# A change to a kernel

A Trainium2 kernel in raw Bass. Each change is traced through the code before it is run; then its result is given, and at the end why.

## The inputs

From the reference program:

~~~python
kernel_name = 'mk_conv_attn_hybrid_d2_conv_nhwc128_r4_65f8a1'
~~~

The reference program's inputs, by name, type and shape:

~~~text
x: float32 [8, 16, 16, 32]
L0_conv_w_in: float32 [32, 32]
L0_conv_b_in: float32 [32]
L0_conv_dw_w: float32 [3, 3, 1, 32]
L0_conv_dw_b: float32 [32]
L0_conv_ln_g: float32 [32]
L0_conv_ln_b: float32 [32]
L0_conv_w_off: float32 [32, 144]
L0_conv_b_off: float32 [144]
L0_conv_w_msk: float32 [32, 72]
L0_conv_b_msk: float32 [72]
L0_conv_w_out: float32 [32, 32]
L0_conv_b_out: float32 [32]
L1_ffn_router_w: float32 [32, 8]
L1_ffn_router_b: float32 [8]
L1_ffn_expert_w: float32 [8, 32, 32]
L1_ffn_expert_b: float32 [8, 32]
~~~

## The kernel

This version passes the check below. Parts that the changes do not touch are left out, as marked.

~~~python
from contextlib import ExitStack
import concourse.bass as bass
from concourse import mybir
F32 = mybir.dt.float32
I32 = mybir.dt.int32
ALU = mybir.AluOpType
ACT = mybir.ActivationFunctionType
AX = mybir.AxisListType.X
NI, H, W, C = 8, 16, 16, 32
P = NI * H
G, GC = 8, 4
K = 3
NP = K * K
NOFF, NMSK = 2 * NP * G, NP * G
NPROJ = NOFF + NMSK
PAD = 2 * NI
D = K
TW = 2 * K - 1
CHUNKS = ((0, 4), (4, 8), (12, 4))
MAXG = 8 * G
SLOTS = 5
HALVES = 2
GA = 2
GI = NI // GA
GT = GI * HALVES
NT = NI * HALVES
NE = 8
GN_EPS, CONV_EPS, LN_EPS = 1e-5, 1e-6, 1e-5
SCORE_BOUND = float(C)
MAGIC = 1597463007.0
OUT_OF_RACE = -1e30
WARM = (6, 6, 1, 2, 2, 5, 14, 3, 0, 0, 9, 7, 0, 4, 3, 1, 5)
def bcast(ap, dim, n):
    shape = list(ap.shape)
    return ap.unsqueeze(dim).to_broadcast(shape[:dim] + [n] + shape[dim:])
def window(x0, nx):
    spans = [(s, max(0, -s - x0), min(nx, W - s - x0)) for s in range(1 - K, K)]
    return sorted(spans, key=lambda t: (t[2] - t[1] != nx, t[0]))
def hybrid_block(nc, a, out):
    with ExitStack() as ctx:
        def sb(name, shape, dt=F32):
            return ctx.enter_context(nc.sbuf_tensor(name, shape, dt))
        def sem(name):
            return ctx.enter_context(nc.semaphore(name))
# ... lines 45 to 57 left out
        ident = wide_ident[:, PAD:PAD + P]
# ... lines 59 to 81 left out
        expert_b_bd = sb("expert_b_bd", [GT * NE, GT, C])
# ... lines 83 to 135 left out
        probs = image_all[:, 0:H // 2, :].rearrange("p y j -> p (y j)").rearrange(
            "p (n h s) -> p n h s", n=NI, h=HALVES)
        att_d = sb("att_d", [P, NT])
        attT = sb("attT", [P, GA, HALVES * P])
        att_r = sb("att_r", [P, NT])
        tok2 = sb("tok2", [P, NT, C])
        tok2_ln = sb("tok2_ln", [P, NT, C])
        ln2T = sb("ln2T", [P, GA, HALVES, P])
        lsame = sb("lsame", [P, NT, NE])
        first = sb("first", [P, NT, NE])
        second = sb("second", [P, NT, NE])
        l_rest = sb("l_rest", [P, NT, NE])
        top = sb("top", [P, 6, NT])
        gate = sb("gate", [P, NT, NE])
        gateT = sb("gateT", [GT * NE, GA, P])
        gated = image_flat[:, NI * HALVES * HALVES * P:].rearrange(
            "p (a n h e c) -> p a n h e c", a=GA, n=GI, h=HALVES, e=NE)
        last_sum = sb("last_sum", [P, 2, HALVES, C])
        result = sb("result", [P, NT, C])
        nw = sb("nw", [P, 2, GT])
        ps = ctx.enter_context(nc.psum_tensor("ps", [P, 8, 512], F32))
        image_dram = nc.dram_tensor("image_dram", [P, W * C], F32).ap()
        x_in, vec_in, w_in_in, b_in_in, proj_in, tok_in, late_in, img_stored, img_spread, stored = (
            sem(n) for n in ("x_in", "vec_in", "w_in_in", "b_in_in", "proj_in", "tok_in", "late_in",
                             "img_stored", "img_spread", "stored"))
        pool_step, step, table_step = sem("pool_step"), sem("step"), sem("table_step")
        ones_ready, consts, w_in_ready, proj_w_ready, x_tok_ready, late_ready, y_weights_ready, x_weights_ready = (
            sem(n) for n in ("ones_ready", "consts", "w_in_ready", "proj_w_ready", "x_tok_ready", "late_ready",
                             "y_weights_ready", "x_weights_ready"))
        (vec_T, x_mean, x_var, xT_done, conv_done, x_proj_done, conv_T, proj_done, images_done, flag_sum,
         taps_used, sampT_done, conv_out, lnT_done, scores_done, pv_done, att_done, ln2T_done, logits_done,
         gateT_done, experts_done, mixed) = (
            sem(n) for n in ("vec_T", "x_mean", "x_var", "xT_done", "conv_done", "x_proj_done", "conv_T",
                             "proj_done", "images_done", "flag_sum", "taps_used", "sampT_done", "conv_out",
                             "lnT_done", "scores_done", "pv_done", "att_done", "ln2T_done", "logits_done", "gateT_done",
                             "experts_done", "mixed"))
        (x_squared, gn_std_ready, conv_squared, conv_std_ready, x_proj_ready, gT_ready, probs_ready, abs_ready,
         hats_ready, over_ready, sampT_ready, tok_squared, tok_std_ready, lnT_ready, exp_done, attT_ready, ln2T_ready,
         tok2_squared, tok2_std_ready, gap_exp, gateT_ready, copied) = (
            sem(n) for n in ("x_squared", "gn_std_ready", "conv_squared", "conv_std_ready", "x_proj_ready",
                             "gT_ready", "probs_ready", "abs_ready", "hats_ready", "over_ready", "sampT_ready",
                             "tok_squared", "tok_std_ready", "lnT_ready", "exp_done", "attT_ready", "ln2T_ready",
                             "tok2_squared", "tok2_std_ready", "gap_exp", "gateT_ready", "copied"))
        (seg_ready, conv_w_ready, x_summed, x_centred, x_sqsummed, x_normed, xnT_ready, conv_summed, conv_normed,
         logits_read, over_added, flag_ready, taps_ready, samp_ready, tok_centred, tok_summed, tok_normed,
         tok2_centred, tok2_summed, tok2_normed, gap_ready, gate_ready, gated_ready, result_ready) = (
            sem(n) for n in ("seg_ready", "conv_w_ready", "x_summed", "x_centred", "x_sqsummed", "x_normed",
                             "xnT_ready", "conv_summed", "conv_normed", "logits_read", "over_added",
                             "flag_ready", "taps_ready", "samp_ready", "tok_centred", "tok_summed",
                             "tok_normed", "tok2_centred", "tok2_summed", "tok2_normed", "gap_ready",
                             "gate_ready", "gated_ready", "result_ready"))
        block = ctx.enter_context(nc.Block())
        def pbank(b, n=512, at=0):
            return ps[:, b, at:at + n]
        proj_ps = ps[:, :, :].rearrange("p b (t j) -> p (b t) j", t=2)
        CHUNK_SLOT = (12, 4, 0)
        IMG0 = 3
        ACC = (2, 0, 1)
        CONV_OUT = PV = 3
        SCORE = (5, 6)
        EXPERT = (7, 0, 5, 6)
        ROW_OF = (0, 1, 2, 5, 8)
        ORDER = ((4, 3, 2, 1, 0), (0, 1, 4, 2, 3), (4, 0, 1, 2, 3))
        IMAGE_ORDER = (3, 4, 2, 1, 0)
        def part(buf, ch, per, pattern, **sizes):
            x0, nx = CHUNKS[ch]
            return buf[:, per * x0 * G:per * (x0 + nx) * G].rearrange(pattern, **sizes)
        def hat_of(ch):
            return part(hat, ch, 2 * NP * D, "p (s d j) -> p s d j", s=2 * NP, d=D)
        def weight_views(ch):
            n = CHUNKS[ch][1] * G
            return (my[:, ch % 2, 0:D * NP * n].rearrange("p (d s j) -> p d s j", d=D, s=NP),
                    coef[:, ch % 2, 0:D * K * TW * n].rearrange("p (r t j) -> p r t j", r=D * K, t=TW),
                    side1[:, ch % 2, 0:D * K * D * n].rearrange("p (r t j) -> p r t j", r=D * K, t=D),
                    side2[:, ch % 2, 0:D * K * n].rearrange("p (r j) -> p r j", r=D * K))
        def y_weights(engine, ch):
            return engine.tensor_tensor(weight_views(ch)[0], bcast(part(prob, ch, NP, "p (s j) -> p s j", s=NP), 1, D),
                                        hat_of(ch)[:, NP:2 * NP, :, :].rearrange("p s d j -> p d s j"), ALU.mult)
        def x_weights(engine, ch, dy):
            weight, rows, s1, s2 = weight_views(ch)
            hats = hat_of(ch)
            def pair(kx, d0, d1):
                return (bcast(weight[:, dy, kx * K:(kx + 1) * K, :], 2, d1 - d0),
                        hats[:, kx * K:(kx + 1) * K, d0:d1, :])
            r = slice(dy * K, (dy + 1) * K)
            engine.tensor_tensor(rows[:, r, 0:3, :], *pair(0, 0, 3), ALU.mult)
            engine.tensor_tensor(s1[:, r, :, :], *pair(1, 0, 3), ALU.mult)
            engine.tensor_tensor(rows[:, r, 3:5, :], *pair(2, 1, 3), ALU.mult)
            return engine.tensor_tensor(s2[:, r, :].unsqueeze(2), *pair(2, 0, 1), ALU.mult)
        def tokens_of(t, ga, h, q2):
            return t.rearrange("n y (b q) c -> q (y b) n c", q=4)[2 * h + q2, :, ga * GI:(ga + 1) * GI, :]
        def store(engine, ga, h):
            for q2 in range(2):
                engine.dma_start(tokens_of(out, ga, h, q2),
                                 result[64 * q2:64 * q2 + 64, ga * GT + h * GI:ga * GT + (h + 1) * GI, :]
                                 ).then_inc(stored, 16)
        @block.sync
        def _(sp):
            sp.dma_start(x_rows[:, :], a["x"].rearrange("n y x c -> y n (x c)")).then_inc(x_in, 16)
            sp.dma_start(vec_rows[0:NP, :, :], bcast(a["dw_w"].rearrange("y x o c -> (y x o) c"), 1, 4)).then_inc(vec_in, 16)
            sp.dma_start(w_in4[:, :], a["w_in"].unsqueeze(0).to_broadcast([4, C, C])).then_inc(w_in_in, 16)
            sp.dma_start(proj_raw[0:96, 0:NOFF], a["w_off"].unsqueeze(0).to_broadcast([3, C, NOFF])).then_inc(proj_in, 16)
            sp.dma_start(proj_raw[0:96, NOFF:NPROJ], a["w_msk"].unsqueeze(0).to_broadcast([3, C, NMSK])).then_inc(proj_in, 16)
            sp.dma_start(b_in_row[:, :], a["b_in"].unsqueeze(0)).then_inc(b_in_in, 16)
            sp.dma_start(proj_raw[96:97, 0:NOFF], a["b_off"].unsqueeze(0)).then_inc(proj_in, 16)
            sp.dma_start(proj_raw[96:97, NOFF:NPROJ], a["b_msk"].unsqueeze(0)).then_inc(proj_in, 16)
            sp.dma_start(b_out_all[:, :], a["b_out"].unsqueeze(0).to_broadcast([P, C])).then_inc(tok_in, 16)
            for ga in range(GA):
                for h in range(HALVES):
                    for q2 in range(2):
                        sp.dma_start(x_tok[64 * q2:64 * q2 + 64, ga, h, :, :],
                                     tokens_of(a["x"], ga, h, q2)).then_inc(tok_in, 16)
            for q in range(4):
                sp.dma_start(expert4[q * C:(q + 1) * C, :, :],
                             a["expert_w"].rearrange("e d c -> d e c")).then_inc(late_in, 16)
            sp.dma_start(expert_b8[:, :], a["expert_b"].unsqueeze(0).to_broadcast([GT, NE, C])).then_inc(late_in, 16)
            sp.dma_start(router4[:, :], a["router_w"].unsqueeze(0).to_broadcast([4, C, NE])).then_inc(late_in, 16)
            sp.dma_start(w_out4[:, :], a["w_out"].unsqueeze(0).to_broadcast([4, C, C])).then_inc(late_in, 16)
            sp.dma_start(router_b_row[:, :], a["router_b"].unsqueeze(0)).then_inc(late_in, 16)
            sp.wait_ge(flag_ready, 1)
            far = sp.value_load(flag[0:1, 0:1], min_val=0, max_val=1)
            with sp.If(far > 0):
                sp.wait_ge(x_proj_ready, 1)
                sp.dma_start(image_dram, x_proj[:, :]).then_inc(img_stored, 16)
                sp.wait_ge(img_stored, 16)
                sp.wait_ge(taps_used, len(CHUNKS) * TW)
                for n in range(NI):
                    sp.dma_start(image_all[n:P:NI, :, :],
                                 image_dram[n:P:NI, :].unsqueeze(0).to_broadcast([H, H, W * C])
                                 ).then_inc(img_spread, 16)
            sp.wait_ge(copied, 1)
            store(sp, 0, 0)
            store(sp, 0, 1)
            sp.wait_ge(result_ready, 1)
            store(sp, 1, 0)
            sp.wait_ge(stored, GA * 4 * 16)
        @block.gpsimd
        def _(g):
            count = [0]
            def then(ins):
                count[0] += 1
                ins.then_inc(pool_step, 1)
                g.wait_ge(pool_step, count[0])
            def where(view, pattern, base, mult, op, fill):
                return g.affine_select(out=view, in_=view, compare_op=op, fill=fill, base=base,
                                       pattern=pattern, channel_multiplier=mult)
            g.memset(ones[:, :], 1.0).then_inc(ones_ready, 1)
            then(g.memset(wide_ident[:, :], 0.0))
            where(wide_ident[:, :], [[-1, P + 2 * PAD]], PAD, 1, ALU.not_equal, 1.0).then_inc(consts, 1)
            g.memset(eps[:, 0:1], GN_EPS)
            g.memset(eps[:, 1:2], CONV_EPS)
            g.memset(neg_bound[:, :], -SCORE_BOUND)
            g.memset(minus_one[:, :], -1.0)
            g.memset(conv_w[:, :, :, :], 0.0).then_inc(consts, 1)
            g.memset(xnT[:, :, :, :], 0.0).then_inc(consts, 1)
            then(g.memset(quad_mask[:, :], 1.0))
            then(where(quad_mask[:, :], [[-32, 4]], 0, 1, ALU.is_ge, 0.0))
            then(where(quad_mask[:, :], [[32, 4]], 31, -1, ALU.is_ge, 0.0))
            g.wait_ge(w_in_in, 16)
            g.tensor_tensor(w_in_bd[:, :, :], bcast(w_in4[:, :], 1, 4), bcast(quad_mask[:, :], 2, C),
                            ALU.mult).then_inc(w_in_ready, 1)
            then(g.memset(gT[:, 5, :], 0.0))
            g.memset(gT[96:97, :, :], 1.0).then_inc(consts, 1)
            g.wait_ge(consts, 4)
            then(g.tensor_tensor(proj_mask[:, :], quad_mask[0:97, 0:3],
                                 quad_mask[0:97, 3:4].to_broadcast([97, 3]), ALU.add))
            g.wait_ge(proj_in, 4 * 16)
            for q in range(3):
# ... lines 304 to 306 left out
                ins = g.tensor_scalar(proj_w[:, q, NOFF:NPROJ].rearrange("p (s g) -> p s g", g=G),
                                      proj_raw[:, NOFF:NPROJ].rearrange("p (g s) -> p s g", g=G),
                                      proj_mask[:, q:q + 1], None, ALU.mult)
            ins.then_inc(proj_w_ready, 1)
            g.wait_ge(tok_in, 9 * 16)
            xt = x_tok[:, :, :, :, :].rearrange("p a h n c -> p (a h n) c")
            g.tensor_tensor(xt, xt, bcast(b_out_all[:, :], 1, NT), ALU.add).then_inc(x_tok_ready, 1)
            g.wait_ge(late_in, 8 * 16)
            g.tensor_tensor(w_out_bd[:, :, :], bcast(w_out4[:, :], 1, 4), bcast(quad_mask[:, :], 2, C),
                            ALU.mult).then_inc(late_ready, 1)
            g.tensor_tensor(router_bd[:, :, :], bcast(router4[:, :], 1, 4), bcast(quad_mask[:, :], 2, NE),
                            ALU.mult).then_inc(late_ready, 1)
            then(g.memset(tile_mask[:, :], 1.0))
            then(where(tile_mask[:, :], [[-NE, GT]], 0, 1, ALU.is_ge, 0.0))
            then(where(tile_mask[:, :], [[NE, GT]], NE - 1, -1, ALU.is_ge, 0.0))
            g.tensor_tensor(expert_b_bd[:, :, :], bcast(expert_b8[:, :], 1, GT),
                            bcast(tile_mask[:, :], 2, C), ALU.mult).then_inc(late_ready, 1)
            g.iota(priority[:, :], [[-1, NE]], base=NE, channel_multiplier=0,
                   allow_small_or_imprecise_dtypes=True)
            for x0, nx in CHUNKS:
                g.iota(coord_x[:, NP * x0:NP * (x0 + nx)].rearrange("p (i j x) -> p i j x", i=K, j=K),
                       [[1, K], [0, K], [1, nx]], base=x0 - 1, channel_multiplier=0,
                       allow_small_or_imprecise_dtypes=True)
            g.iota(coord_ky[:, :], [[0, K], [1, K]], base=-1, channel_multiplier=0,
                   allow_small_or_imprecise_dtypes=True)
            g.iota(part_no[:, :], [[0, 1]], base=0, channel_multiplier=1)
            g.iota(pixel_no[:, :], [[1, W]], base=0, channel_multiplier=0,
                   allow_small_or_imprecise_dtypes=True).then_inc(late_ready, 1)
            for ch in range(1, len(CHUNKS)):
                g.wait_ge(hats_ready, ch + 1)
                g.wait_ge(taps_ready, (ch - 1) * TW + 1)
                y_weights(g, ch).then_inc(y_weights_ready, 1)
            g.wait_ge(y_weights_ready, len(CHUNKS) - 1)
            for dy in range(D):
                ins = x_weights(g, len(CHUNKS) - 1, dy)
            ins.then_inc(x_weights_ready, 1)
        @block.tensor
        def _(pe):
            def keep_warm(bank, n):
                for _ in range(n):
                    pe.matmul(pbank(bank, P), ident, ident, start=True, stop=True)
            pe.wait_ge(consts, 1)
            keep_warm(7, WARM[0])
            pe.wait_ge(seg_ready, 1)
            pe.wait_ge(x_summed, 1)
            pe.matmul(pbank(0, C), seg_mean[:, :], x_sum[:, :], start=True, stop=True).then_inc(x_mean, 1)
            keep_warm(7, WARM[1])
            pe.wait_ge(x_sqsummed, 1)
            pe.matmul(pbank(0, C), seg_mean[:, :], x_sqsum[:, :], start=True, stop=True).then_inc(x_var, 1)
            keep_warm(7, WARM[2])
            pe.wait_ge(vec_in, 4 * 16)
            pe.transpose(pbank(1, 12), vec_rows[:, :, :].rearrange("r q c -> r (q c)"),
                         ident[0:12, 0:12]).then_inc(vec_T, 1)
            keep_warm(7, WARM[3])
            pe.wait_ge(x_normed, 1)
# ... lines 362 to 377 left out
            pe.wait_ge(b_in_in, 16)
            pe.wait_ge(ones_ready, 1)
            pe.matmul(pbank(3), ones[0:1, :], bcast(b_in_row[:, :], 1, W), start=True, stop=False,
                      skip_group_check=True)
            pe.wait_ge(w_in_ready, 1)
            for b in range(4):
                ins = pe.matmul(pbank(3, P, b * P), xnT[:, b, 1:1 + H, :], w_in_bd[:, :, :],
# ... lines 385 to 394 left out
            keep_warm(7, WARM[5])
            pe.wait_ge(proj_w_ready, 1)
            for ch, (x0, nx) in enumerate(CHUNKS):
                pe.wait_ge(gT_ready, 1 if ch == 0 else 3)
# ... lines 399 to 405 left out
            for ch, tys in ((0, IMAGE_ORDER[:2]), (1, IMAGE_ORDER[2:])):
                pe.wait_ge(abs_ready, ch + 1)
                pe.wait_ge(hats_ready, ch + 1)
                for ty in tys:
                    at = PAD + NI * (ty - (K - 1))
                    pe.matmul(pbank(IMG0 + ty), wide_ident[:, at:at + P],
                              x_proj[:, :], start=True, stop=True).then_inc(images_done, 1)
            for ch, (x0, nx) in enumerate(CHUNKS):
                if ch == 1:
                    pe.wait_ge(over_added, 1)
                    pe.matmul(ps[0:1, 1, 0:1], over_all[:, :], ones[:, 0:1], start=True, stop=True).then_inc(flag_sum, 1)
                    pe.wait_ge(flag_ready, 1)
                for ty in range(TW):
# ... lines 419 to 432 left out
            ins.then_inc(sampT_done, 1)
            pe.wait_ge(late_ready, 1)
            for ga in range(GA):
                pe.wait_ge(sampT_ready, ga + 1)
# ... lines 437 to 443 left out
            def channels_first(bank, src, ga):
                for h in range(HALVES):
                    i = ga * GT + h * GI
                    t = pe.transpose(pbank(bank, P, h * P), src[:, i:i + GI, :], ident)
                return t
            def scores(n):
                ga, q = n // GI, n % GI
                if n >= 2:
                    pe.wait_ge(exp_done, n - 1)
                for h in range(HALVES):
                    ins = pe.matmul(pbank(SCORE[n % 2], 2 * P, h * 2 * P), lnT[q * C:(q + 1) * C, ga, h, :],
                                    lnT[q * C:(q + 1) * C, ga, :, :], start=True, stop=True)
                ins.then_inc(scores_done, 1)
            def weighted(n):
                ga, q = n // GI, n % GI
                pe.wait_ge(exp_done, n + 1)
                for h in range(HALVES):
                    ins = pe.matmul(ps[q * C:(q + 1) * C, PV + ga, 0:HALVES * P], tok_ln[:, ga * GT + h * GI + q, :],
                                    probs[:, n, h, :], start=(h == 0), stop=(h == HALVES - 1))
                ins.then_inc(pv_done, 1)
            def att_to_tokens(ga):
                pe.wait_ge(attT_ready, ga + 1)
                for h in range(HALVES):
                    ins = pe.transpose(pbank(PV + ga, P, (HALVES + h) * P), attT[:, ga, h * P:(h + 1) * P], ident)
                ins.then_inc(att_done, 1)
            def router_bias():
                pe.matmul(pbank(1, GT * NE), ones[0:1, :], bcast(router_b_row[:, :], 1, GT), start=True,
                          stop=False, skip_group_check=True)
            def router(ga):
                pe.wait_ge(ln2T_ready, ga + 1)
                for h in range(HALVES):
                    ins = pe.matmul(pbank(1, GI * NE, h * GI * NE), ln2T[:, ga, h, :], router_bd[:, :, :],
                                    start=False, stop=True, skip_group_check=True)
                ins.then_inc(logits_done, 1)
            def residual(ga):
                g = slice(ga * GT, (ga + 1) * GT)
                total = pbank(PV + ga, GT * C)
                pe.wait_ge(gate_ready, ga + 1)
                pe.transpose(ps[0:GT * NE, 1, P:2 * P], gate[:, g, :], ident).then_inc(gateT_done, 1)
                pe.matmul(total, ident, tok2[:, g, :], start=True, stop=False, skip_group_check=True)
                pe.wait_ge(gateT_ready, ga + 1)
                pe.matmul(total, gateT[:, ga, :], expert_b_bd[:, :, :], start=False, stop=False, skip_group_check=True)
            def sum_experts(ga, images):
                pe.wait_ge(gated_ready, ga * GI + images)
                by_tile = pbank(PV + ga, GT * C).rearrange("p (h n c) -> p h n c", h=HALVES, n=GI)[:, :, 0:images, :]
                for e in range(NE):
                    ins = pe.matmul(by_tile, ident, gated[:, ga, 0:images, :, e, :].rearrange("p n h c -> p h n c"),
                                    start=False, stop=(e == NE - 1), skip_group_check=True)
                ins.then_inc(mixed, 1)
            def experts(ga):
                for q in range(GI):
                    if ga > 0:
                        pe.wait_ge(gated_ready, (ga - 1) * GI + q + 1)
                    for h in range(HALVES):
                        ins = pe.matmul(pbank(EXPERT[q], NE * C, h * NE * C), ln2T[q * C:(q + 1) * C, ga, h, :],
                                        expert4[q * C:(q + 1) * C, :, :], start=True, stop=True)
                    ins.then_inc(experts_done, 1)
            for ga in range(GA):
                pe.wait_ge(tok_normed, ga + 1)
                channels_first(2 - ga, tok_ln, ga).then_inc(lnT_done, 1)
            keep_warm(7, WARM[7])
# ... lines 505 to 514 left out
                if n == GI - 1:
                    att_to_tokens(0)
            keep_warm(7, WARM[9])
            att_to_tokens(1)
            keep_warm(7, WARM[10])
            pe.wait_ge(late_ready, 4)
            router_bias()
            pe.wait_ge(tok2_normed, 1)
            channels_first(2, tok2_ln, 0).then_inc(ln2T_done, 1)
            router(0)
            experts(0)
            keep_warm(2, WARM[16])
            residual(0)
            router_bias()
            pe.wait_ge(tok2_normed, 2)
            channels_first(2, tok2_ln, 1).then_inc(ln2T_done, 1)
            router(1)
            experts(1)
            sum_experts(0, GI)
            residual(1)
            sum_experts(1, 2)
        @block.scalar
        def _(act):
            def load_table(func, done):
                act.activation(table[:, :], ones[0:1, 0:1], func).then_inc(table_step, 1)
                act.wait_ge(table_step, done)
            act.wait_ge(ones_ready, 1)
            load_table(ACT.Sqrt, 1)
            for i, name in enumerate(("dw_b", "ln_g", "ln_b")):
                act.dma_start(vec_rows[NP + i:NP + i + 1, :, :],
                              a[name].unsqueeze(0).unsqueeze(0).to_broadcast([1, 4, C])).then_inc(vec_in, 16)
            act.wait_ge(consts, 2)
            act.wait_ge(x_centred, 1)
            act.activation(x_sq[:, :], x_cent[:, :], ACT.Square).then_inc(x_squared, 1)
            act.wait_ge(x_var, 1)
            act.activation(gn_std[:, :], pbank(0, C), ACT.Sqrt, bias=eps[:, 0:1]).then_inc(gn_std_ready, 1)
            act.wait_ge(consts, 3)
            act.wait_ge(xT_done, 1)
            act.activation(xnT[:, :, 1:1 + H, :], pbank(4).rearrange("p (b y n) -> p b y n", b=4, n=NI),
                           ACT.Copy).then_inc(xnT_ready, 1)
            act.wait_ge(conv_done, 1)
            act.activation(c_sq[:, :], pbank(2), ACT.Square).then_inc(conv_squared, 1)
            act.wait_ge(conv_summed, 1)
            act.activation(c_std[:, :], c_sum[:, :], ACT.Sqrt, bias=eps[:, 1:2], scale=1.0 / C).then_inc(conv_std_ready, 1)
            load_table(ACT.Gelu, 2)
            act.wait_ge(consts, 4)
            act.wait_ge(conv_w_ready, 1)
            for lo, hi, n in ((0, 2, 96), (2, 5, 96), (5, 6, 32)):
# ... lines 563 to 568 left out
            act.wait_ge(x_proj_done, 1)
            act.activation(x_proj[:, :], pbank(3), ACT.Copy).then_inc(x_proj_ready, 1)
            load_table(ACT.Exp, 3)
            for ch, (x0, nx) in enumerate(CHUNKS):
# ... lines 573 to 585 left out
                act.wait_ge(abs_ready, ch + 1)
                act.activation(here[:, :, 1, :], ab, ACT.Copy, bias=1.0, scale=-1.0).then_inc(hats_ready, 1)
                act.activation(over[:, 0:2 * NP * nx * G], absoff[:, 0:2 * NP * nx * G], ACT.Relu,
                               bias=minus_one[:, :], accum_out=over_sum[:, ch:ch + 1]).then_inc(over_ready, 1)
            load_table(ACT.Sqrt, 4)
            act.wait_ge(sampT_done, 1)
            for ga in range(GA):
                act.activation(sampT[:, ga * GI:(ga + 1) * GI, :, :].rearrange("p n y b -> p b y n"),
                               pbank(7).rearrange("p (b y n) -> p b y n", b=4, n=NI)[:, :, :, ga * GI:(ga + 1) * GI],
                               ACT.Copy).then_inc(sampT_ready, 1)
            def squares(ga, centred, squared):
                g = slice(ga * GT, (ga + 1) * GT)
                act.wait_ge(centred, ga + 1)
                act.activation(tok_q[:, g, :], tok_c[:, g, :], ACT.Square).then_inc(squared, 1)
            def deviation(ga, summed, times, ready):
                g = slice(ga * GT, (ga + 1) * GT)
                act.wait_ge(summed, times)
                act.activation(tok_d[:, g], tok_v[:, g], ACT.Sqrt, bias=eps[:, 0:1], scale=1.0 / C).then_inc(ready, 1)
            def exp_scores(n):
                ga, q = n // GI, n % GI
                act.wait_ge(scores_done, n + 1)
                for h in range(HALVES):
                    i = ga * GT + h * GI + q
                    ins = act.activation(probs[:, n, h, :], pbank(SCORE[n % 2], 2 * P, h * 2 * P), ACT.Exp,
                                         bias=neg_bound[:, :], accum_out=att_d[:, i:i + 1])
                ins.then_inc(exp_done, 1)
            def keep_attT(ga):
                act.wait_ge(pv_done, (ga + 1) * GI)
                act.activation(attT[:, ga, :], pbank(PV + ga, HALVES * P), ACT.Copy).then_inc(attT_ready, 1)
            def keep_lnT(dst, ga, bank, done, ready):
                act.wait_ge(done, ga + 1)
                act.activation(dst[:, ga, :, :].rearrange("p h t -> p (h t)"), pbank(bank, 2 * P), ACT.Copy).then_inc(ready, 1)
            def gates(ga):
                g = slice(ga * GT, (ga + 1) * GT)
                act.wait_ge(gap_ready, ga + 1)
                act.activation(top[:, 2, g], top[:, 1, g], ACT.Exp).then_inc(gap_exp, 1)
                if ga == 1:
                    act.wait_ge(mixed, 1)
                    act.activation(result[:, 0:GT, :].rearrange("p t c -> p (t c)"), pbank(PV, GT * C), ACT.Copy
                                   ).then_inc(copied, 1)
                act.wait_ge(gateT_done, ga + 1)
                act.activation(gateT[:, ga, :], ps[0:GT * NE, 1, P:2 * P], ACT.Copy).then_inc(gateT_ready, 1)
            squares(0, tok_centred, tok_squared)
            squares(1, tok_centred, tok_squared)
            deviation(0, tok_summed, 1, tok_std_ready)
            deviation(1, tok_summed, 2, tok_std_ready)
            load_table(ACT.Exp, 5)
            keep_lnT(lnT, 0, 2, lnT_done, lnT_ready)
            exp_scores(0)
            keep_lnT(lnT, 1, 1, lnT_done, lnT_ready)
            for n in range(1, GI):
                exp_scores(n)
            keep_attT(0)
            exp_scores(GI)
            exp_scores(GI + 1)
            squares(0, tok2_centred, tok2_squared)
            exp_scores(GI + 2)
            exp_scores(GI + 3)
            keep_attT(1)
            load_table(ACT.Sqrt, 6)
            keep_lnT(ln2T, 0, 2, ln2T_done, ln2T_ready)
            squares(1, tok2_centred, tok2_squared)
            deviation(1, tok2_summed, 1, tok2_std_ready)
            load_table(ACT.Exp, 7)
            gates(0)
            keep_lnT(ln2T, 1, 2, ln2T_done, ln2T_ready)
            gates(1)
            act.wait_ge(result_ready, 1)
            store(act, 1, 1)
        @block.vector
        def _(v):
            count = [0]
            def then(ins):
                count[0] += 1
                ins.then_inc(step, 1)
                v.wait_ge(step, count[0])
            v.wait_ge(consts, 1)
            then(v.tensor_reduce(same_image[:, :], ident.rearrange("p (y n) -> p n y", n=NI), AX, ALU.add))
            v.tensor_scalar(seg_mean[:, :].rearrange("p (y n) -> p y n", n=NI), bcast(same_image[:, :], 1, H),
                            1.0 / (H * W), None, ALU.mult).then_inc(seg_ready, 1)
            then(v.tensor_reduce(centring[:, :], ident.rearrange("p (q c) -> p c q", c=C), AX, ALU.add))
            v.tensor_scalar(centring[:, :], centring[:, :], -1.0 / C, None, ALU.add)
            v.wait_ge(x_in, 16)
            v.tensor_reduce(x_sum[:, :], x_rows[:, :].rearrange("p (x c) -> p c x", c=C), AX,
                            ALU.add).then_inc(x_summed, 1)
            v.wait_ge(x_mean, 1)
# ... lines 672 to 684 left out
            then(ins)
            v.wait_ge(consts, 2)
            taps_c = vec_cols[:, 0:NP].rearrange("p (s d) -> p d s", s=K)
            v.tensor_scalar(conv_bias[:, :], ones[:, :], vec_cols[:, 9:10], 0.25, ALU.mult, ALU.mult)
            def tap_weights(xi):
                q = slice(32 * xi, 32 * xi + 32)
                return v.tensor_tensor(conv_w[q, :, xi:xi + K, :],
                                       centring[q, :].unsqueeze(1).unsqueeze(1).to_broadcast([32, K, K, C]),
                                       bcast(taps_c[q, :, :], 3, C), ALU.mult)
# ... lines 694 to 697 left out
            v.wait_ge(conv_squared, 1)
            v.tensor_reduce(c_sum[:, :], c_sq[:, :].rearrange("p (x c) -> p x c", c=C), AX, ALU.add).then_inc(conv_summed, 1)
            v.wait_ge(conv_std_ready, 1)
            then(v.reciprocal(c_rstd[:, :], c_std[:, :]))
# ... lines 702 to 704 left out
            def mask_logits(ch):
                x0, nx = CHUNKS[ch]
                slot = CHUNK_SLOT[ch]
                v.wait_ge(proj_done, ch + 1)
                logits = proj_ps[:, slot:slot + nx, NOFF:NPROJ]
                lm = l_max[:, x0 * G:(x0 + nx) * G].rearrange("p (x g) -> p x g", g=G)
                then(v.tensor_reduce(lm, logits.rearrange("p x (s g) -> p x g s", g=G), AX, ALU.max))
                v.tensor_tensor(part(prob, ch, NP, "p (s x g) -> p x s g", s=NP, g=G),
                                logits.rearrange("p x (s g) -> p x s g", g=G), bcast(lm, 2, NP),
                                ALU.subtract).then_inc(logits_read, 1)
            def denominators(ch):
                x0, nx = CHUNKS[ch]
                j = slice(x0 * G, (x0 + nx) * G)
                v.wait_ge(probs_ready, ch + 1)
                then(v.tensor_reduce(den[:, j], part(prob, ch, NP, "p (s j) -> p j s", s=NP), AX, ALU.add))
                v.reciprocal(rden[:, j], den[:, j])
            def by_window_column(ch, dys=range(D)):
                _, rows, s1, s2 = weight_views(ch)
                r = slice(dys[0] * K, (dys[-1] + 1) * K)
                then(v.tensor_tensor(rows[:, r, 1:4, :], rows[:, r, 1:4, :], s1[:, r], ALU.add))
                then(v.tensor_tensor(rows[:, r, 2, :], rows[:, r, 2, :], s2[:, r], ALU.add))
            def window_row_1(ch):
                rows = weight_views(ch)[1]
                then(v.tensor_tensor(rows[:, 1], rows[:, 1], rows[:, 3], ALU.add))
            def window_rows_2_3(ch):
                rows = weight_views(ch)[1]
                then(v.tensor_tensor(rows[:, 2], rows[:, 2], rows[:, 4], ALU.add))
                then(v.tensor_tensor(rows[:, 2:6:3], rows[:, 2:6:3], rows[:, 6:8], ALU.add))
# ... lines 733 to 773 left out
            v.wait_ge(over_ready, len(CHUNKS))
            v.tensor_reduce(over_all[:, :], over_sum[:, :], AX, ALU.add).then_inc(over_added, 1)
            v.wait_ge(y_weights_ready, 1)
            then(x_weights(v, 1, 0))
            by_window_column(1, [0])
            v.wait_ge(flag_sum, 1)
            v.tensor_scalar(flag[:, :], ps[0:1, 1, 0:1], 0.0, None, ALU.is_gt).then_inc(flag_ready, 1)
            products(1, [0])
            then(x_weights(v, 1, 1))
# ... lines 783 to 790 left out
            denominators(2)
            v.wait_ge(x_weights_ready, 1)
            by_window_column(2)
            products(2, [4, 0])
# ... lines 795 to 799 left out
            with v.If(far > 0):
                v.wait_ge(img_spread, NI * 16)
                v.wait_ge(late_ready, 4)
                v.wait_ge(taps_used, len(CHUNKS) * TW)
                v.tensor_scalar(row_no[:, :], part_no[:, :], NI.bit_length() - 1, None, ALU.logical_shift_right)
# ... lines 805 to 823 left out
                def nearness(coords, number):
                    v.tensor_scalar(gen_d[:, :], coords[:, :], number, 1.0, ALU.subtract, ALU.add)
                    v.drain()
                    v.tensor_scalar(gen_q[:, :], gen_d[:, :], -1.0, 2.0, ALU.mult, ALU.add)
                    v.drain()
                    v.tensor_tensor(gen_d[:, :], gen_d[:, :], gen_q[:, :], ALU.min)
                    v.drain()
# ... lines 831 to 854 left out
            for ch, (x0, nx) in enumerate(CHUNKS):
                v.wait_ge(taps_used, (ch + 1) * TW)
                v.tensor_tensor(samp[:, x0 * C:(x0 + nx) * C].rearrange("p (j c) -> p j c", c=GC),
                                      pbank(ACC[ch], nx * C).rearrange("p (j c) -> p j c", c=GC),
                                      bcast(rden[:, x0 * G:(x0 + nx) * G], 2, GC), ALU.mult).then_inc(samp_ready, 1)
            def group(ga):
                return slice(ga * GT, (ga + 1) * GT)
            def centre(ga, src, centred):
                g = group(ga)
                then(v.tensor_reduce(tok_s[:, g], src[:, g, :], AX, ALU.add))
                v.scalar_tensor_tensor(out=tok_c[:, g, :], in0=bcast(tok_s[:, g], 2, C), scalar=-1.0 / C,
                                       in1=src[:, g, :], op0=ALU.mult, op1=ALU.add).then_inc(centred, 1)
            def sum_squares(ga, squared):
                v.wait_ge(squared, ga + 1)
                return v.tensor_reduce(tok_v[:, group(ga)], tok_q[:, group(ga), :], AX, ALU.add)
            def scale(ga, dst, normed):
                g = group(ga)
                v.tensor_tensor(dst[:, g, :], tok_c[:, g, :], bcast(tok_r[:, g], 2, C), ALU.mult).then_inc(normed, 1)
            def by_deviation(ga, dst, ready, times, normed):
                v.wait_ge(ready, times)
                then(v.reciprocal(tok_r[:, group(ga)], tok_d[:, group(ga)]))
                scale(ga, dst, normed)
            def inv_sqrt(y, src, factor, epsilon):
                var, t = nw[:, 0, :], nw[:, 1, :]
                then(v.tensor_scalar(var, src, factor, epsilon, ALU.mult, ALU.add))
                then(v.tensor_scalar(t.bitcast(I32), var.bitcast(I32), 1, None, ALU.logical_shift_right))
                then(v.tensor_scalar(y.bitcast(I32), t.bitcast(I32), -1.0, MAGIC, ALU.mult, ALU.add))
                for _ in range(3):
                    then(v.scalar_tensor_tensor(out=t, in0=y, scalar=-0.5, in1=y, op0=ALU.mult, op1=ALU.mult))
                    then(v.tensor_tensor(t, t, var, ALU.mult))
                    then(v.scalar_tensor_tensor(out=y, in0=t, scalar=1.5, in1=y, op0=ALU.add, op1=ALU.mult))
            v.wait_ge(x_tok_ready, 1)
            for ga in range(GA):
                v.wait_ge(conv_out, ga + 1)
# ... lines 889 to 895 left out
            def attended(ga):
                g = group(ga)
                v.wait_ge(exp_done, (ga + 1) * GI)
                then(v.reciprocal(att_r[:, g], att_d[:, g]))
                v.wait_ge(att_done, ga + 1)
                o = pbank(PV + ga, GT * C, HALVES * P).rearrange("p (t c) -> p t c", c=C)
                then(v.tensor_tensor(tok2[:, g, :], o, bcast(att_r[:, g], 2, C), ALU.mult))
                then(v.tensor_tensor(tok2[:, g, :], tok2[:, g, :], tok[:, g, :], ALU.add))
                centre(ga, tok2, tok2_centred)
            def choose(ga):
                g = group(ga)
                gap, e, total, rtotal, mark = (top[:, i, g] for i in range(1, 6))
                marks = lsame[:, g, :]
                v.wait_ge(logits_done, ga + 1)
                v.wait_ge(late_ready, 4)
                logit = pbank(1, GT * NE).rearrange("p (t e) -> p t e", e=NE)
                then(v.tensor_reduce(top[:, 0, g], logit, AX, ALU.max))
                then(v.tensor_tensor(l_rest[:, g, :], logit, bcast(top[:, 0, g], 2, NE), ALU.subtract))
                then(v.scalar_tensor_tensor(out=marks, in0=l_rest[:, g, :], scalar=0.0, in1=bcast(priority[:, :], 1, GT),
                                            op0=ALU.is_equal, op1=ALU.mult))
                then(v.tensor_reduce(mark, marks, AX, ALU.max))
                then(v.tensor_tensor(first[:, g, :], marks, bcast(mark, 2, NE), ALU.is_equal))
                then(v.scalar_tensor_tensor(out=l_rest[:, g, :], in0=first[:, g, :], scalar=OUT_OF_RACE,
                                            in1=l_rest[:, g, :], op0=ALU.mult, op1=ALU.add))
                v.tensor_reduce(gap, l_rest[:, g, :], AX, ALU.max).then_inc(gap_ready, 1)
                v.wait_ge(gap_ready, ga + 1)
                then(v.tensor_tensor(marks, l_rest[:, g, :], bcast(gap, 2, NE), ALU.is_equal))
                then(v.tensor_tensor(marks, marks, bcast(priority[:, :], 1, GT), ALU.mult))
                v.tensor_reduce(mark, marks, AX, ALU.max)
                v.wait_ge(gap_exp, ga + 1)
                then(v.tensor_scalar(total, e, 1.0, None, ALU.add))
                v.reciprocal(rtotal, total)
                then(v.tensor_tensor(second[:, g, :], marks, bcast(mark, 2, NE), ALU.is_equal))
                then(v.tensor_tensor(second[:, g, :], second[:, g, :], bcast(e, 2, NE), ALU.mult))
                then(v.tensor_tensor(second[:, g, :], first[:, g, :], second[:, g, :], ALU.add))
                v.tensor_tensor(gate[:, g, :], second[:, g, :], bcast(rtotal, 2, NE), ALU.mult).then_inc(gate_ready, 1)
                v.wait_ge(gate_ready, ga + 1)
            def gated_experts(ga):
                by_image = gate[:, group(ga), :].rearrange("p (h q) e -> p q h e", h=HALVES)
                for q in range(GI):
                    v.wait_ge(experts_done, ga * GI + q + 1)
                    v.tensor_tensor(gated[:, ga, q, :, :, :], pbank(EXPERT[q]).rearrange("p (h e c) -> p h e c", h=HALVES, e=NE),
                                    bcast(by_image[:, q, :, :], 3, C), ALU.mult).then_inc(gated_ready, 1)
            attended(0)
            then(sum_squares(0, tok2_squared))
            inv_sqrt(tok_r[:, group(0)], tok_v[:, group(0)], 1.0 / C, LN_EPS)
            scale(0, tok2_ln, tok2_normed)
            attended(1)
            sum_squares(1, tok2_squared).then_inc(tok2_summed, 1)
            choose(0)
            by_deviation(1, tok2_ln, tok2_std_ready, 1, tok2_normed)
            gated_experts(0)
            choose(1)
            gated_experts(1)
            v.wait_ge(gated_ready, GA * GI)
            for i in range(2):
                ins = v.tensor_reduce(last_sum[:, i, :, :], gated[:, 1, 2 + i, :, :, :].rearrange("p h e c -> p h c e"),
                                      AX, ALU.add)
            then(ins)
            v.wait_ge(mixed, 2)
            by_image = result[:, group(1), :].rearrange("p (h n) c -> p n h c", n=GI)
            summed = pbank(PV + 1, GT * C).rearrange("p (h n c) -> p n h c", h=HALVES, n=GI)
            v.tensor_copy(by_image[:, 0:2], summed[:, 0:2])
            v.tensor_tensor(by_image[:, 2:4], summed[:, 2:4], last_sum[:, :, :, :], ALU.add).then_inc(result_ready, 1)
_ARGS = {"x": "x", "L0_conv_w_in": "w_in", "L0_conv_b_in": "b_in", "L0_conv_dw_w": "dw_w",
         "L0_conv_dw_b": "dw_b", "L0_conv_ln_g": "ln_g", "L0_conv_ln_b": "ln_b", "L0_conv_w_off": "w_off",
         "L0_conv_b_off": "b_off", "L0_conv_w_msk": "w_msk", "L0_conv_b_msk": "b_msk",
         "L0_conv_w_out": "w_out", "L0_conv_b_out": "b_out", "L1_ffn_router_w": "router_w",
         "L1_ffn_router_b": "router_b", "L1_ffn_expert_w": "expert_w", "L1_ffn_expert_b": "expert_b"}
def kernel(**inputs):
    import numpy as np
    import concourse.bacc as bacc
    from concourse.bass_utils import run_bass_kernel_spmd as run
    nc = bacc.Bacc("TRN2", target_bir_lowering=False, num_devices=1)
    arrays, aps = {}, {}
    for name, short in _ARGS.items():
        arr = np.ascontiguousarray(inputs[name])
        arrays[f"in_{short}"] = arr
        aps[short] = nc.dram_tensor(f"in_{short}", arr.shape, F32, kind="ExternalInput").ap()
    out = nc.dram_tensor("out_dram", (NI, H, W, C), F32, kind="ExternalOutput").ap()
# ... lines 976 to 978 left out
~~~

## The check

Each version is built for the chip and then run in the instruction-level simulator with its race detector on. The run must end, and the outputs must be finite and agree with the reference within bounds. A version can fail by a data race, a semaphore race, a deadlock, NaN or inf, wrong values, a read of memory that it has not written, or a refusal by the build. The simulator fills memory that was never written with NaN and refuses most reads of bytes that still belong to an earlier tile.

## Change 1, to the kernel above

~~~diff
--- before.py
+++ after.py
@@ -150,7 +150,7 @@
         gateT = sb("gateT", [GT * NE, GA, P])
         gated = image_flat[:, NI * HALVES * HALVES * P:].rearrange(
             "p (a n h e c) -> p a n h e c", a=GA, n=GI, h=HALVES, e=NE)
-        last_sum = sb("last_sum", [P, 2, HALVES, C])
+        moe = sb("moe", [P, GA, GI, HALVES, C])
         result = sb("result", [P, NT, C])
         nw = sb("nw", [P, 2, GT])
         ps = ctx.enter_context(nc.psum_tensor("ps", [P, 8, 512], F32))
@@ -159,23 +159,23 @@
             sem(n) for n in ("x_in", "vec_in", "w_in_in", "b_in_in", "proj_in", "tok_in", "late_in",
                              "img_stored", "img_spread", "stored"))
         pool_step, step, table_step = sem("pool_step"), sem("step"), sem("table_step")
-        ones_ready, consts, w_in_ready, proj_w_ready, x_tok_ready, late_ready, y_weights_ready, x_weights_ready = (
+        ones_ready, consts, w_in_ready, proj_w_ready, x_tok_ready, late_ready, y_weights_ready, x_weights_ready, pair_summed = (
             sem(n) for n in ("ones_ready", "consts", "w_in_ready", "proj_w_ready", "x_tok_ready", "late_ready",
-                             "y_weights_ready", "x_weights_ready"))
+                             "y_weights_ready", "x_weights_ready", "pair_summed"))
         (vec_T, x_mean, x_var, xT_done, conv_done, x_proj_done, conv_T, proj_done, images_done, flag_sum,
          taps_used, sampT_done, conv_out, lnT_done, scores_done, pv_done, att_done, ln2T_done, logits_done,
-         gateT_done, experts_done, mixed) = (
+         gateT_done, experts_done, residual_done) = (
             sem(n) for n in ("vec_T", "x_mean", "x_var", "xT_done", "conv_done", "x_proj_done", "conv_T",
                              "proj_done", "images_done", "flag_sum", "taps_used", "sampT_done", "conv_out",
                              "lnT_done", "scores_done", "pv_done", "att_done", "ln2T_done", "logits_done", "gateT_done",
-                             "experts_done", "mixed"))
+                             "experts_done", "residual_done"))
         (x_squared, gn_std_ready, conv_squared, conv_std_ready, x_proj_ready, gT_ready, probs_ready, abs_ready,
          hats_ready, over_ready, sampT_ready, tok_squared, tok_std_ready, lnT_ready, exp_done, attT_ready, ln2T_ready,
-         tok2_squared, tok2_std_ready, gap_exp, gateT_ready, copied) = (
+         tok2_squared, tok2_std_ready, gap_exp, gateT_ready, residual_kept) = (
             sem(n) for n in ("x_squared", "gn_std_ready", "conv_squared", "conv_std_ready", "x_proj_ready",
                              "gT_ready", "probs_ready", "abs_ready", "hats_ready", "over_ready", "sampT_ready",
                              "tok_squared", "tok_std_ready", "lnT_ready", "exp_done", "attT_ready", "ln2T_ready",
-                             "tok2_squared", "tok2_std_ready", "gap_exp", "gateT_ready", "copied"))
+                             "tok2_squared", "tok2_std_ready", "gap_exp", "gateT_ready", "residual_kept"))
         (seg_ready, conv_w_ready, x_summed, x_centred, x_sqsummed, x_normed, xnT_ready, conv_summed, conv_normed,
          logits_read, over_added, flag_ready, taps_ready, samp_ready, tok_centred, tok_summed, tok_normed,
          tok2_centred, tok2_summed, tok2_normed, gap_ready, gate_ready, gated_ready, result_ready) = (
@@ -263,10 +263,10 @@
                     sp.dma_start(image_all[n:P:NI, :, :],
                                  image_dram[n:P:NI, :].unsqueeze(0).to_broadcast([H, H, W * C])
                                  ).then_inc(img_spread, 16)
-            sp.wait_ge(copied, 1)
+            sp.wait_ge(result_ready, 1)
             store(sp, 0, 0)
             store(sp, 0, 1)
-            sp.wait_ge(result_ready, 1)
+            sp.wait_ge(result_ready, 2)
             store(sp, 1, 0)
             sp.wait_ge(stored, GA * 4 * 16)
         @block.gpsimd
@@ -340,6 +340,20 @@
             for dy in range(D):
                 ins = x_weights(g, len(CHUNKS) - 1, dy)
             ins.then_inc(x_weights_ready, 1)
+            for pair in range(GA * GI // 2 - 1):
+                ga, q = pair // 2, pair % 2 * 2
+                g.wait_ge(gated_ready, 2 * pair + 2)
+                x = gated[:, ga, q:q + 2, :, :, :].rearrange("p q h e c -> p (q h) (e c)")
+                for n in (NE * C // 2, NE * C // 4):
+                    then(g.tensor_tensor(x[:, :, 0:n], x[:, :, 0:n], x[:, :, n:2 * n], ALU.add))
+                g.tensor_tensor(moe[:, ga, q:q + 2, :, :].rearrange("p q h c -> p (q h) c"), x[:, :, 0:C], x[:, :, C:2 * C],
+                                ALU.add).then_inc(pair_summed, 1)
+                if pair == 1:
+                    g.wait_ge(pair_summed, 2)
+                    g.wait_ge(residual_kept, 1)
+                    res = result[:, 0:GT, :].rearrange("p (h q) c -> p h q c", h=HALVES)
+                    g.tensor_tensor(res, res, moe[:, 0, :, :, :].rearrange("p q h c -> p h q c"), ALU.add
+                                    ).then_inc(result_ready, 1)
         @block.tensor
         def _(pe):
             def keep_warm(bank, n):
@@ -482,14 +496,8 @@
                 pe.transpose(ps[0:GT * NE, 1, P:2 * P], gate[:, g, :], ident).then_inc(gateT_done, 1)
                 pe.matmul(total, ident, tok2[:, g, :], start=True, stop=False, skip_group_check=True)
                 pe.wait_ge(gateT_ready, ga + 1)
-                pe.matmul(total, gateT[:, ga, :], expert_b_bd[:, :, :], start=False, stop=False, skip_group_check=True)
-            def sum_experts(ga, images):
-                pe.wait_ge(gated_ready, ga * GI + images)
-                by_tile = pbank(PV + ga, GT * C).rearrange("p (h n c) -> p h n c", h=HALVES, n=GI)[:, :, 0:images, :]
-                for e in range(NE):
-                    ins = pe.matmul(by_tile, ident, gated[:, ga, 0:images, :, e, :].rearrange("p n h c -> p h n c"),
-                                    start=False, stop=(e == NE - 1), skip_group_check=True)
-                ins.then_inc(mixed, 1)
+                pe.matmul(total, gateT[:, ga, :], expert_b_bd[:, :, :], start=False, stop=True,
+                          skip_group_check=True).then_inc(residual_done, 1)
             def experts(ga):
                 for q in range(GI):
                     if ga > 0:
@@ -524,15 +532,13 @@
             router(0)
             experts(0)
             keep_warm(2, WARM[16])
-            residual(0)
             router_bias()
             pe.wait_ge(tok2_normed, 2)
             channels_first(2, tok2_ln, 1).then_inc(ln2T_done, 1)
             router(1)
+            residual(0)
             experts(1)
-            sum_experts(0, GI)
             residual(1)
-            sum_experts(1, 2)
         @block.scalar
         def _(act):
             def load_table(func, done):
@@ -619,10 +625,6 @@
                 g = slice(ga * GT, (ga + 1) * GT)
                 act.wait_ge(gap_ready, ga + 1)
                 act.activation(top[:, 2, g], top[:, 1, g], ACT.Exp).then_inc(gap_exp, 1)
-                if ga == 1:
-                    act.wait_ge(mixed, 1)
-                    act.activation(result[:, 0:GT, :].rearrange("p t c -> p (t c)"), pbank(PV, GT * C), ACT.Copy
-                                   ).then_inc(copied, 1)
                 act.wait_ge(gateT_done, ga + 1)
                 act.activation(gateT[:, ga, :], ps[0:GT * NE, 1, P:2 * P], ACT.Copy).then_inc(gateT_ready, 1)
             squares(0, tok_centred, tok_squared)
@@ -649,8 +651,11 @@
             load_table(ACT.Exp, 7)
             gates(0)
             keep_lnT(ln2T, 1, 2, ln2T_done, ln2T_ready)
+            act.wait_ge(residual_done, 1)
+            act.activation(result[:, 0:GT, :].rearrange("p t c -> p (t c)"), pbank(PV, GT * C), ACT.Copy
+                           ).then_inc(residual_kept, 1)
             gates(1)
-            act.wait_ge(result_ready, 1)
+            act.wait_ge(result_ready, 2)
             store(act, 1, 1)
         @block.vector
         def _(v):
@@ -948,15 +953,14 @@
             choose(1)
             gated_experts(1)
             v.wait_ge(gated_ready, GA * GI)
-            for i in range(2):
-                ins = v.tensor_reduce(last_sum[:, i, :, :], gated[:, 1, 2 + i, :, :, :].rearrange("p h e c -> p h c e"),
-                                      AX, ALU.add)
-            then(ins)
-            v.wait_ge(mixed, 2)
-            by_image = result[:, group(1), :].rearrange("p (h n) c -> p n h c", n=GI)
-            summed = pbank(PV + 1, GT * C).rearrange("p (h n c) -> p n h c", h=HALVES, n=GI)
-            v.tensor_copy(by_image[:, 0:2], summed[:, 0:2])
-            v.tensor_tensor(by_image[:, 2:4], summed[:, 2:4], last_sum[:, :, :, :], ALU.add).then_inc(result_ready, 1)
+            then(v.tensor_reduce(moe[:, 1, 2:4, :, :].rearrange("p q h c -> p (q h) c"),
+                                 gated[:, 1, 2:4, :, :, :].rearrange("p q h e c -> p (q h) c e"), AX, ALU.add))
+            v.wait_ge(residual_done, 2)
+            v.wait_ge(pair_summed, 3)
+            v.wait_ge(result_ready, 1)
+            v.tensor_tensor(result[:, group(1), :].rearrange("p (h q) c -> p h q c", h=HALVES),
+                            pbank(PV + 1, GT * C).rearrange("p (h q c) -> p h q c", h=HALVES, q=GI),
+                            moe[:, 1, :, :, :].rearrange("p q h c -> p h q c"), ALU.add).then_inc(result_ready, 1)
 _ARGS = {"x": "x", "L0_conv_w_in": "w_in", "L0_conv_b_in": "b_in", "L0_conv_dw_w": "dw_w",
          "L0_conv_dw_b": "dw_b", "L0_conv_ln_g": "ln_g", "L0_conv_ln_b": "ln_b", "L0_conv_w_off": "w_off",
          "L0_conv_b_off": "b_off", "L0_conv_w_msk": "w_msk", "L0_conv_b_msk": "b_msk",
~~~

### Trace

1. Hunks in order.
 - Buffers: `last_sum` [P,2,2,C] goes; `moe` [P,GA,GI,HALVES,C] comes.
 - Semaphores: `pair_summed`, `residual_done` and `residual_kept` come; `mixed` and `copied` go.
 - sync: stores of group 0 wait `result_ready` 1, and the store of (1,0) waits `result_ready` 2.
 - gpsimd: a loop over three pairs folds experts in place in `gated`, writes `moe`, and adds `moe[:, 0]` into `result[:, 0:GT]`.
 - tensor: `sum_experts` goes; the last residual matmul gets `stop=True` and `residual_done`.
 - tensor order: `residual(0)` moves from before the second `router_bias()` to after `router(1)`.
 - scalar: the copy of bank PV to `result` leaves `gates(1)` and stands after `keep_lnT(ln2T, 1, ...)`; the last store waits `result_ready` 2.
 - vector: the tail reduces the last pair into `moe[:, 1, 2:4]` and adds PSUM bank 4.

2. `moe` holds 2*4*2*32 = 512 fp32, which is 2048 B per partition, against 128 fp32 (512 B) for `last_sum`. The growth is 1536 B. The full total cannot be formed because allocations are left out.

3. Pool loop by hand, `range(3)`.
 - Pair 0: ga 0, q 0, `gated_ready` >= 2. Pair 1: ga 0, q 2, >= 4. Pair 2: ga 1, q 0, >= 6.
 - Vector writes `gated` in the order ga*4+q+1, so each pair is complete at its wait.
 - View `x` is p, 4, 256. n = 128 adds e+4 to e; n = 64 adds e+2; the last add joins [0:32] and [32:64]. All eight experts are summed.
 - The two in-place adds go through `then`, which waits on `pool_step`, so each fold is ordered before the next read. Inputs and output are SBUF, legal for Pool.

4. Who writes `moe` before its reads? Pool covers [0,0:2], [0,2:4] and [1,0:2]; vector covers [1,2:4] under `then`. Pool reads `moe[:, 0]` after `pair_summed` 2. Vector reads `moe[:, 1]` after `pair_summed` 3 and its own step. All regions are covered under those names.

5. Can `result_ready` 1 be met by the wrong increment? Pool increments once, at pair 1. Vector has `v.wait_ge(result_ready, 1)` before its own increment, so value 1 is always Pool's and value 2 always vector's.

6. The new scalar copy reads bank 3 after `residual_done` 1, the stop matmul of `residual(0)`. Pool waits `residual_kept` 1 before it reads and writes `result`. The data are ordered, provided that `residual(0)` runs at all.

7. PSUM bank 1 after the move of `residual(0)`. PE now runs:
 - `router(0)` (waits `ln2T_ready` 1, increments `logits_done` to 1)
 - `experts(0)` (its wait is under `if ga > 0`, so none)
 - `keep_warm(2, WARM[16])`, five matmuls in bank 2
 - `router_bias()`, a `start=True` matmul into `pbank(1, GT * NE)`, columns 0 to 63

 What holds this write until `choose(0)` has read the logits there? Vector waits `logits_done` 1, then reads `pbank(1, 64)` in `tensor_reduce` and again in the subtract. Formerly `pe.wait_ge(gate_ready, ga + 1)` in `residual(0)` stood between. Now the next PE wait is `pe.wait_ge(tok2_normed, 2)`, which comes after the write. The write and those reads have no order. The Trainium skill's PSUM page says that the hardware does not arbitrate a bank shared by TensorE and VectorE, and asks for semaphore guards by bank. This is a real race, whose effect depends on how the two streams meet and on how the detector judges them.

8. The wait chain through the same move. Could `residual(0)` be needed earlier than it now stands? `gates(0)` on scalar runs:
 - `act.wait_ge(gap_ready, 1)`, met by `choose(0)`
 - the Exp, incrementing `gap_exp` to 1
 - `act.wait_ge(gateT_done, 1)`

 `gateT_done` is incremented only by the transpose inside `residual(ga)`. The first such increment is in `residual(0)`.

9. On PE, `residual(0)` stands behind `router(1)`, whose first line is `pe.wait_ge(ln2T_ready, ga + 1)`, that is `ln2T_ready` >= 2.
 - First increment: `keep_lnT(ln2T, 0, 2, ln2T_done, ln2T_ready)`, before `load_table(ACT.Sqrt, 6)` users.
 - Second increment: `keep_lnT(ln2T, 1, 2, ln2T_done, ln2T_ready)`, on scalar after `gates(0)`.

 Scalar cannot pass `gates(0)` until PE issues the gate transpose. PE cannot reach the transpose until scalar has done the second `keep_lnT`. The Trainium skill's PSUM page gives ScalarE a strict FIFO queue, and the wait is in program order on that engine, so the later activation does not overtake it.

10. Does any other engine break the cycle? `ln2T_ready` is passed only to the two `keep_lnT` calls. `gateT_done` appears once as an increment, in `residual`. PE reaches the blocked point: `tok2_normed` 2 comes from `by_deviation(1, ...)`, which follows `choose(0)` and needs `gap_exp` 1 and `tok2_std_ready` 1, both given before scalar's stuck wait. `channels_first(2, tok2_ln, 1)` then gives `ln2T_done` 2. At that point PE holds at `ln2T_ready` >= 2 with the value 1, and scalar holds at `gateT_done` >= 1 with the value 0.

11. The other engines stop behind them. Vector does `gated_experts(0)` from `experts_done` 1 to 4, then waits `logits_done` 2 in `choose(1)`. Pool finishes pairs 0 and 1 up to `residual_kept` 1, which scalar never gives. Sync waits `result_ready` 1.

12. Vector's tail, briefly: its PSUM input is one operand, with `moe` in SBUF, and it waits `residual_done` 2 from `residual(1)`. That part is sound but never reached.

13. Weighing. The cycle between `act.wait_ge(gateT_done, 1)` and `pe.wait_ge(ln2T_ready, 2)` closes on every schedule, whatever the timings and values. The unordered `router_bias()` write against the logit reads lies slightly earlier and is the rival finding if the detector reports it at once. By certainty the hang ranks first: the forecast is that the run does not end.

Verdict before the run: it deadlocks (chance of passing: 2 in 100).

### Result

The version failed with a data race.

~~~text
PsumBankConflict: PSUM bank conflict (core 0): PE WRITE(ps) and the earlier DVE READ(ps) both use PSUM bank 1, partitions 0-31, and nothing orders them: the earlier instruction is DVE instruction #156 and engine PE is only synchronized with DVE instructions through #148.
Prior Instruction I-1078 : DVE TensorTensor wait:S[step]>=63 out=[dt.float32@l_rest_set:[[128, 128], [1, 64]]] in=[dt.float32@ps_set+512:[[4096, 128], [1, 64]], dt.float32@top_set:[[96, 128], [1, 8], [0, 8]]] op=AluOpType.subtract  update:S[step]++1
Current Instruction I-545 :  PE Matmult out=[dt.float32@ps_set+512:[[4096, 128], [1, 64]]] in=[dt.float32@router_b_row_set:[[8, 1], [0, 8], [1, 8]], dt.float32@ones_set:[[128, 1], [1, 128]]] start_tensor_calc=True stop_tensor_calc=False tile_size=(32, 128) tile_position=(0, 0) 
~~~

## Trying a fix

Step 7 found it: the current instruction is `router_bias()`'s matmul into bank 1; the prior is the subtract in `choose(0)`, DVE #156, past PE's #148. Moving `residual(0)` removed the `gate_ready` wait and closed the cycle of steps 8 to 10. Restoring only its position cures both.

~~~diff
--- before.py
+++ after.py
@@ -533,9 +533,9 @@
             experts(0)
             keep_warm(2, WARM[16])
+            residual(0)
             router_bias()
             pe.wait_ge(tok2_normed, 2)
             channels_first(2, tok2_ln, 1).then_inc(ln2T_done, 1)
             router(1)
-            residual(0)
             experts(1)
             residual(1)
~~~

`gate_ready` 1 now orders both logit reads before the bias write, and `gateT_ready` 1 orders scalar's bank 1 read before it. The early transpose also releases `gates(0)`, so `ln2T_ready` reaches 2. The main risk is the Pool folds and the new tail, which the failed run never completed. Their regions, counts and waits close when recounted: `pair_summed` 3, `residual_done` 2, `result_ready` 2. The patch adds no memory, so a pass is likely. Chance of passing: 93 in 100.

The patched version passed the check.

The pass confirms the order of `residual(0)` before `router_bias()` and, with it, the Pool folds and the new tail; the patched version was not run on a chip. The patch cures the fault and gives up one part of the change, the late place of `residual(0)`. The cycle of steps 8 to 10 was not tested alone. Keeping the late place would also need its gate transpose kept apart from `choose(1)`'s reads in bank 1.

## Why change 1 failed

The rule is on the PSUM page of the Trainium skill: two engines on one bank and quadrant need a semaphore between them. Before the change `pe.wait_ge(gate_ready, ga + 1)` gave it. That page reports error 1004 and wrong reads on a collision, and the overwrite could replace logits before they are read, so a chip can give wrong results when timing lets the accesses meet or swap. The cycle would hang it in any case (not run).

The trace in hindsight. Step 7 found the reported pair. The error is in step 13, which ranked the hang first "by certainty" after step 7 had made the effect of the race depend on how the streams meet and how the detector judges them. The checker objects to missing order. Step 10 itself requires `tok2_normed` 2, hence all of `choose(0)`, before PE can stick, so both accesses of the pair precede the hang on every schedule. That was printed.

The cycle of steps 8 to 10 still follows from the code, though no run showed it by itself. The patched version lacks it, because the transpose of `residual(0)` again comes before `router(1)` and lets scalar leave `gates(0)`.

To carry over. When a block is moved later on PE, list the waits it carried and check each PSUM write that now precedes them against the other engines' reads and writes in the same bank and quadrants. If a deadlock is also found, ask whether the unordered pair must execute before the engines stick, since the race is then met first.
